# A change to a kernel

A Trainium2 kernel in raw Bass. Each change is traced through the code before it is run; then its result is given, and at the end why.

## The inputs

The reference program's inputs, by name, type and shape:

~~~text
L0_attn_x: float32 [8, 256, 256]
L0_attn_time_decay: float32 [256]
L0_attn_time_first: float32 [256]
L0_attn_time_mix_k: float32 [256]
L0_attn_time_mix_v: float32 [256]
L0_attn_time_mix_r: float32 [256]
L0_attn_Wk: float32 [256, 256]
L0_attn_Wv: float32 [256, 256]
L0_attn_Wr: float32 [256, 256]
L0_attn_Wo: float32 [256, 256]
L0_ffn_gate_w: float32 [8, 256]
L0_ffn_gate_proj: float32 [8, 176, 256]
L0_ffn_up_proj: float32 [8, 176, 256]
L0_ffn_down_proj: float32 [8, 256, 176]
L1_attn_q_w: float32 [256, 256]
L1_attn_q_b: float32 [256]
L1_attn_k_w: float32 [256, 256]
L1_attn_k_b: float32 [256]
L1_attn_v_w: float32 [256, 256]
L1_attn_v_b: float32 [256]
L1_attn_o_w: float32 [256, 256]
L1_attn_o_b: float32 [256]
L1_ffn_w1: float32 [704, 256]
L1_ffn_w2: float32 [704, 256]
L1_ffn_w3: float32 [256, 704]
~~~

## The kernel

This version passes the check below. Parts that the changes do not touch are left out, as marked.

~~~python
from contextlib import ExitStack
import concourse.bass as bass
from concourse import mybir
P = 128
F32 = mybir.dt.float32
F32R = mybir.dt.float32r
U32 = mybir.dt.uint32
I32 = mybir.dt.int32
ALU = mybir.AluOpType
ACT = mybir.ActivationFunctionType
AX_X = mybir.AxisListType.X
B, T, C = 8, 256, 256
KC = C // P
NT = T // P
E, F = 8, 176
# ... lines 16 to 35 left out
NTILE = NTOK // P
# ... lines 37 to 40 left out
FULL_AT = 5
# ... lines 42 to 44 left out
FIRST = -(-(2 * FULL_AT * T - E * (P - 1)) // P)
SECOND = TILES - FIRST
MOST = FULL_AT * T // P
EARLY = FIRST + NT * E - min(NT, MOST) - min(NT, FIRST - MOST)
# ... lines 49 to 63 left out
def build(nc, xT, x, vecs, rows, consts, mask, Wk, Wv, Wr, Wo, gate_w, w_gate, w_up, w_down,
          Wq3, Wk3, Wv3, Wo3, W1, W2, W3, out):
    ctx = ExitStack()
    with ctx:
        def sb(name, shape, dt=F32):
            return ctx.enter_context(nc.sbuf_tensor(name, shape, dt))
        def sem(name):
            return ctx.enter_context(nc.semaphore(name))
        xg = nc.dram_tensor("xg", (ROWS, C), F32, kind="Internal").ap()
        yg = nc.dram_tensor("yg", (TILES * P, C), F32, kind="Internal").ap()
        bank = [ctx.enter_context(nc.psum_tensor(f"bank{i}", [P, 512], F32)) for i in range(8)]
        def halves(i):
            return bank[i][:, :].rearrange("p (k t) -> p k t", k=2)
# ... lines 77 to 91 left out
        before = sb("before", [P, P])
# ... lines 93 to 130 left out
        pos_f = sb("pos_f", [P, NTILE, 2])
# ... lines 132 to 140 left out
        pos = sb("pos", [P, NTILE, 2], U32)
# ... lines 142 to 149 left out
        where1 = sb("where1", [P, 2, FIRST])
# ... lines 151 to 172 left out
        arena = sb("arena", [P, 12800])
# ... lines 174 to 245 left out
        cexp_ok, aexp_ok, bexp_ok, gate_ok, state_ok, cv_ok, d_ok, z_ok, act_step, inv_ok, y_ok = map(
            sem, ("cexp_ok", "aexp_ok", "bexp_ok", "gate_ok", "state_ok", "cv_ok", "d_ok", "z_ok",
                  "act_step", "inv_ok", "y_ok"))
        o1_ok, x1Tp_ok, x1T_ok, lg_ok, route_step, gap_ok, ix_ok, seen1_ok, seen_ok = map(
            sem, ("o1_ok", "x1Tp_ok", "x1T_ok", "lg_ok", "route_step", "gap_ok", "ix_ok", "seen1_ok", "seen_ok"))
        rank_ok, row_ok, pos_ok, odds_ok, topw_ok, scat_ok, scat2_ok = map(
            sem, ("rank_ok", "row_ok", "pos_ok", "odds_ok", "topw_ok", "scat_ok", "scat2_ok"))
# ... lines 253 to 277 left out
        mv_ok = [sem(f"mv{i}_ok") for i in range(4)]
# ... lines 279 to 284 left out
        def chunked(w):
            return w.rearrange("(k p) d -> p k d", p=P)
        def tiles_of(b):
            return slice(NT * b, NT * (b + 1))
        def chunk(d):
            return slice(d * P, (d + 1) * P)
        block = ctx.enter_context(nc.Block())
        @block.sync
        def _(sp):
            sp.dma_start(raw_kvr[:, 0, :, :], chunked(Wk)).then_inc(in_kvr[0], 16)
            sp.dma_start(xs[0][:, :, 1:], xT_v[0]).then_inc(in_xsb[0], 16)
            for j, w in ((1, Wv), (2, Wr)):
                sp.dma_start(raw_kvr[:, j, :, :], chunked(w)).then_inc(in_kvr[j], 16)
            sp.dma_start(xs[1][:, :, 1:], xT_v[1]).then_inc(in_xsb[1], 16)
            sp.dma_start(wo1[:, :, :], chunked(Wo)).then_inc(in_small, 16)
            sp.dma_start(cst[:, :, :], consts).then_inc(in_small, 16)
            sp.dma_start(gw[:, :, :], chunked(gate_w)).then_inc(in_small, 16)
            for b in range(2):
                sp.dma_start(x1[:, tiles_of(b), :], x_v[b]).then_inc(in_x0, 16)
            sp.wait_ge(in_small, 48)
            for b in range(2, B):
                sp.dma_start(x1[:, tiles_of(b), :], x_v[b]).then_inc(in_x, 16)
            def later(b):
                if b < 4:
                    w = (w_gate, w_up)[b - 2]
                    sp.dma_start(gu[:, b - 2, :, :], w.rearrange("p (k n) -> p k n", k=KC)).then_inc(in_gu, 16)
                if b == 4:
                    sp.wait_ge(zero_ok, 2)
                    for c in range(6):
                        sp.dma_start(dn[c * FE:(c + 1) * FE, 0, :, :], dn_v[c]).then_inc(in_dn, 16)
                    for c in range(6, NCH):
                        sp.dma_start(dn[(c - 5) * FE:(c - 4) * FE, 1, :, :], dn_v[c]).then_inc(in_dn, 16)
                if b == 5:
                    for i, w in enumerate((W1, W2)):
                        sp.dma_start(raw12[:, i, :, :], chunked(w)).then_inc(in_w12, 16)
                if b == 6:
                    last = HID // P
                    sp.dma_start(raw3[:, 0:last, :], chunked(W3[0:last * P, :])).then_inc(in_w3, 16)
                    for p0 in (0, LEFT):
                        sp.dma_start(raw3[p0:p0 + LEFT, last, :], W3[last * P:HID, :]).then_inc(in_w3, 16)
                    sp.dma_start(msk[:, :, :], mask).then_inc(in_late, 16)
                    sp.dma_start(wo3[:, :, :], chunked(Wo3)).then_inc(in_late, 16)
            for b in range(2, B):
                sp.wait_ge(xsl_ok, b - 1)
                sp.dma_start(xs[b % 2][:, :, 1:], xT_v[b]).then_inc(in_xsb[b % 2], 16)
                later(b)
            def row(i):
                return sp.value_load(table[0:1, T_BASE + i:T_BASE + i + 1], min_val=0, max_val=ROWS - P)
            def load(i):
# ... lines 334 to 339 stand in the diff
                load(i)
            sp.wait_ge(zero_ok, 1)
            sp.wait_ge(pads_ok, 1)
            for e in range(E):
                r0 = sp.value_load(table[0:1, T_PAD + e:T_PAD + e + 1], min_val=e * REGION, max_val=e * REGION + NTOK)
                sp.dma_start(xg[bass.ds(r0, P), :], zero[:, :]).then_inc(pad_ok, 16)
            sp.wait_ge(table_ok, 2)
            sp.wait_ge(scat2_ok, 16 * 2 * NT * (B - FULL_AT))
            sp.wait_ge(pad_ok, 16 * E)
            for i in range(FIRST, TILES):
                load(i)
                if i == FIRST + 3:
                    sp.dma_start(raw_kv[:, :, 0:C], chunked(Wk3)).then_inc(in_att, 16)
                    sp.dma_start(raw_kv[:, :, C:2 * C], chunked(Wv3)).then_inc(in_att, 16)
                    sp.dma_start(raw_q[:, :, :], chunked(Wq3)).then_inc(in_att, 16)
                    for j in range(3):
                        sp.dma_start(bias_raw[:, j * C:(j + 1) * C],
                                     rows[j:j + 1, :].broadcast_to([P, C])).then_inc(in_bias, 16)
            for b in range(B):
                sp.wait_ge(x_ok[3], b + 1)
                sp.dma_start(out_v[b], x4[b % 2][:, :, :]).then_inc(out_odd if b % 2 else out_even, 16)
            sp.wait_ge(out_even, 16 * (B // 2))
            sp.wait_ge(out_odd, 16 * (B // 2))
        @block.tensor
        def _(pe):
            def product(dst, pairs):
                for i, (l, r) in enumerate(pairs):
                    last = pe.matmul(dst, l, r, start=i == 0, stop=i == len(pairs) - 1)
                return last
            def split(left, right):
                (lh, ll), (rh, rl) = left, right
                return (lh, rh), (lh, rl), (ll, rh)
            def transposes(src, dst):
                for t in range(NT):
                    for k in range(KC):
                        last = pe.transpose(dst[:, k, chunk(t)], src[:, t, chunk(k)], ident)
                return last
            def project(b, j, dst, done):
                if j == 0:
                    pe.wait_ge(xsl_ok, b + 1)
                if b == 0:
                    pe.wait_ge(wlow_ok, j + 1)
                for d in range(KC):
                    last = product(dst[:, d, :], [
                        pair for k in range(KC) for lag in range(2)
                        for pair in split([w[j][:, lag * KC + k, chunk(d)] for w in (wA_hi, wA_lo)],
                                          [s[b % 2][:, k, 1 - lag:1 - lag + T] for s in (xs_hi, xs_lo)])])
                last.then_inc(done, 1)
            def output(b):
                pe.wait_ge(y_ok, b + 1)
                if b == 0:
                    pe.wait_ge(in_small, 48)
                past(pe, r_ok[0], b)
                for t in range(NT):
                    last = product(halves(4)[:, t, :], [(nn[:, k, chunk(t)], wo1[:, k, :]) for k in range(KC)])
                last.then_inc(o1_ok, 1)
            def turn_x1(b):
# ... lines 397 to 400 left out
                transposes(x1[:, tiles_of(b), :], halves(5)).then_inc(x1Tp_ok, 1)
            def logits(b):
                pe.wait_ge(x1T_ok, b + 1)
                past(pe, ix_ok, b)
                if b >= FULL_AT:
                    pe.wait_ge(asked_ok, valid_at[0])
                if b == B - 1:
                    pe.wait_ge(row_ok, b)
                for t in range(NT):
                    last = product(bank[6][:, t * E:(t + 1) * E],
                                   [(x1T[:, k, chunk(t)], gw[:, k, :]) for k in range(KC)])
                last.then_inc(lg_ok, 1)
            def rank_bank(b):
                return bank[7][:, 0:NT * E] if b <= FULL_AT else bank[6][:, 2 * E:2 * E + NT * E]
            def rank(b):
# ... lines 416 to 420 left out
                if b == FULL_AT:
                    pe.wait_ge(table_ok, 1)
                if b > FULL_AT:
# ... lines 424 to 426 left out
                if b == B - 1:
                    pe.wait_ge(seen_ok, B)
                    pe.matmul(bank[6][:, 4 * E:5 * E], ones[:, :], seen[:, B % 2, 0, :], start=True, stop=False)
                    last = pe.matmul(bank[6][:, 4 * E:5 * E], ones[:, :], region_back[:, :], start=False, stop=True)
                last.then_inc(rank_ok, 1)
            def first_total():
                pe.wait_ge(seen_ok, FULL_AT)
                pe.wait_ge(ix_ok, FULL_AT)
                pe.matmul(bank[6][:, 0:E], ones[:, :], seen[:, FULL_AT % 2, 0, :], start=True, stop=False)
                pe.matmul(bank[6][:, 0:E], ones[:, :], region_back[:, :], start=False, stop=True).then_inc(total_ok, 1)
# ... lines 437 to 439 left out
            def tile_rows(j, dst, src):
                pe.wait_ge(asked_ok, where_at[j])
                pe.matmul(dst, ones[:, :], src, start=True, stop=True).then_inc(looked_ok, 1)
            def a_slot(s):
                old, now, new = s - 2, s - 1, s + 1
# ... lines 445 to 447 left out
                if 0 <= old < B:
                    turn_x1(old)
# ... lines 450 to 452 left out
                if 0 <= old < B:
                    logits(old)
                if 0 <= now < B - 1:
                    output(now)
                if old == FULL_AT - 1:
                    rank(old)
# ... lines 459 to 462 left out
                if 0 <= old < FULL_AT - 1:
                    rank(old)
            pe.wait_ge(cleared, 1)
            for i in range(WARM):
                pe.matmul(bank[7][:, 0:P], ones[:, :], ones[:, :], start=True, stop=True)
            for s in range(-1, B - 1):
                a_slot(s)
            def turn(i):
                if i == 0:
                    pe.wait_ge(ku_ok, B)
                pe.wait_ge(xt_in[i % XT_DEPTH], 16 * (i // XT_DEPTH + 1))
                past(pe, xtT_ok, i)
                for k in range(KC):
                    last = pe.transpose(bank[BANK_XT][:, chunk(k)], xt[:, i % XT_DEPTH, chunk(k)], ident)
                last.then_inc(xtp_ok, 1)
            def expert_of(i):
                if i == 0:
                    pe.wait_ge(table_ok, 1)
                if i == FIRST:
                    pe.wait_ge(table_ok, 2)
                return pe.value_load(table[0:1, T_E + i:T_E + i + 1], min_val=0, max_val=E - 1)
            def gate_up(i, e):
                pe.wait_ge(xtT_ok, i + 1)
                past(pe, h_ok, i - 1)
                if i == 0:
                    pe.wait_ge(in_gu, 32)
                    pe.wait_ge(cv_ok, B - 1)
                if i == 1:
                    pe.wait_ge(gate_ok, B)
                w = gu[:, :, :, :].rearrange("p g k (c e j) -> p g k c e j", e=E, j=FE)
                for k in range(KC):
                    last = pe.matmul(bank[BANK_GU[i % 2]][:, 0:2 * F], xtT[:, i % 2, chunk(k)],
                                     w[:, :, k, :, bass.ds(e, 1), :], start=k == 0, stop=k == KC - 1)
                last.then_inc(gu_ok, 1)
            def turn_hidden(i):
                pe.wait_ge(h_ok, i + 1)
                past(pe, hT_ok, i)
                if i == 0:
                    pe.wait_ge(row_ok, FULL_AT + 1)
                for q, c0 in enumerate((0, F - HALF)):
                    last = pe.transpose(bank[BANK_HT][0:HALF, chunk(q)], h[:, i % 2, c0:c0 + HALF], ident)
                last.then_inc(hTp_ok, 1)
            def down(i, e):
                pe.wait_ge(hT_ok, i + 1)
                past(pe, ysb_ok, i)
                if i == 0:
                    pe.wait_ge(in_dn, 16 * NCH)
                    pe.wait_ge(zero_ok, 2)
                    pe.wait_ge(cv_ok, B)
                for q in range(2):
                    last = pe.matmul(bank[BANK_Y][:, 0:C], hT[0:HALF, i % 2, q, :], dn[0:HALF, q, bass.ds(e, 1), :],
                                     start=q == 0, stop=q == 1)
                last.then_inc(ym_ok, 1)
            experts = {}
            def tile_front(i):
                turn_hidden(i)
                if i + 2 < TILES:
                    gate_up(i + 2, experts[i + 2])
                if i + 3 < TILES:
                    experts[i + 3] = expert_of(i + 3)
            def tile_back(i):
                down(i, experts[i])
                if i + 4 < TILES:
                    turn(i + 4)
            def tile(i):
# ... lines 528 to 547 stand in the diff
            logits(B - 2)
            tile_back(1)
            tile_front(2)
            rank(B - 2)
            tile_back(2)
            turn_x1(B - 1)
            tile_front(3)
            logits(B - 1)
            tile_back(3)
            tile_front(4)
            rank(B - 1)
            pe.wait_ge(asked_ok, taken_at)
            pe.matmul(bank[5][:, 0:E], ones[:, :], taken_e[:, :], start=True, stop=True).then_inc(looked_ok, 1)
            tile_back(4)
            tile_front(5)
            tile_order(1, bank[6][:, 0:1])
            tile_back(5)
            tile_front(6)
            tile_rows(1, bank[6][:, 8 * E:8 * E + 2 * SECOND], where2[:, :, :])
            tile_back(6)
            def turn_x2(b):
                pe.wait_ge(x_ok[1], b + 1)
                if b == 0:
                    pe.wait_ge(r_ok[0], B)
                past(pe, anT_ok, b)
                transposes(x2[b % 2], halves(BANK_TURN)).then_inc(x2Tp_ok, 1)
            for i in range(7, TILES):
                tile_front(i)
                if i == 10:
                    pe.wait_ge(wsum_ok, 3)
                    pe.wait_ge(table_ok, 2)
                    pe.matmul(bank[5][:, 0:3], ones[:, :], wsum[:, :], start=True, stop=True).then_inc(gamma_ok, 1)
                if i == EARLY + 9:
                    turn_x2(0)
                tile_back(i)
            pe.wait_ge(xtT_ok, TILES)
            pe.wait_ge(h_ok, TILES)
            pe.wait_ge(ysb_ok, TILES)
            pe.wait_ge(hT_ok, TILES)
            pe.wait_ge(thr_ok, 1)
            def ternary(b, p):
                if p == 0:
                    pe.wait_ge(x3h_ok, b + 1)
                    pe.wait_ge(x3l_ok, b + 1)
                    if b == 0:
                        pe.wait_ge(quant_ok, 5)
                if p < HALF_PIECE:
                    past(pe, fx_ok, PIECES * b)
                if p == HALF_PIECE and b < B - 1:
# ... lines 597 to 664 left out
            def attend(s):
                pe.wait_ge(kvm_ok, s + 1)
                pe.wait_ge(qp_ok, s + 1)
                for t in range(NT):
                    for d in range(KC):
                        last = pe.matmul(bank[t][:, d * KVW:(d + 1) * KVW], qp[:, d, chunk(t)], kvm[:, d, :],
# ... lines 671 to 724 left out
        def _(act):
# ... lines 726 to 769 left out
            def copy_x1T(b):
                act.wait_ge(x1Tp_ok, b + 1)
                past(act, lg_ok, b)
                copy(x1T[:, :, :], halves(5)).then_inc(x1T_ok, 1)
# ... lines 774 to 778 left out
                    act.wait_ge(wdec_ok, 1)
                for k in range(KC):
                    last = act.activation(eA[:, k, 0:T - 1], eA[:, k, 0:T - 1], ACT.Exp, bias=wdec[:, k:k + 1])
                last.then_inc(aexp_ok, 1)
            def gate_exponentials(s):
                act.wait_ge(carg_ok, s + 1)
                act.activation(eC[:, :, :], eC[:, :, :], ACT.Exp).then_inc(cexp_ok, 1)
                act.wait_ge(rp_mm, s + 1)
                past(act, d_ok, s)
                stepped(act.activation(gate[:, :, :], halves(3), ACT.Relu, bias=floor[:, :]))
                act.activation(gate[:, :, :], gate[:, :, :], ACT.Exp, bias=floor[:, :], scale=-1.0).then_inc(gate_ok, 1)
            def odds(b):
                act.wait_ge(route_step, 4 * b + 1)
                past(act, topw_ok, 3 * b)
                for t in range(NT):
                    last = act.activation(gap[:, t:t + 1], mx8[:, t, 0:1], ACT.Exp, bias=mx8[:, t, 1:2], scale=-1.0)
                last.then_inc(odds_ok, 1)
            def gaps(b):
                act.wait_ge(gap_ok, b - GATED + 1)
                act.activation(gap[:, :], gap[:, :], ACT.Tanh, scale=0.5).then_inc(odds_ok, 1)
            def spread(b):
                act.wait_ge(r_ok[0], b + 1)
                past(act, nm_ok[0], b)
                act.activation(mv[:, 0, :, 0], total[:, :], ACT.Copy, scale=-1.0 / C)
                stepped(act.activation(less[:, :], total[:, :], ACT.Copy, scale=-1.0 / (C * ROOT)))
                for t in range(NT):
                    last = act.activation(squares[:, t, :], x1[:, NT * b + t, :], ACT.Square, bias=less[:, t:t + 1],
                                          scale=1.0 / ROOT, accum_out=mv[:, 0, t, 1:2])
                last.then_inc(mv_ok[0], 1)
            def normalise_x1(b):
                normalise(0, x1[:, tiles_of(b), :], x1[:, tiles_of(b), :], b + 1)
            def reciprocal(s):
                act.wait_ge(d_ok, s + 1)
                stepped(act.activation(dd[:, :, :], dd[:, :, :], ACT.Ln))
                act.activation(dd[:, :, :], dd[:, :, :], ACT.Exp, scale=-1.0).then_inc(inv_ok, 1)
            def a_slot(s):
                old, now, new = s - 2, s - 1, s + 1
                if 0 < s < B - 2:
                    xs_high(s + 2)
                if 0 <= s:
                    exponents_high(s)
                if 0 <= old:
                    copy_x1T(old)
                if 0 <= s:
                    gate_exponentials(s)
                if s == 0:
                    xs_high(2)
                keys(new)
                if 0 <= now:
# ... lines 828 to 834 stand in the diff
            for s in range(-1, B - 1):
                a_slot(s)
            def turned(i):
                act.wait_ge(xtp_ok, i + 1)
                past(act, gu_ok, i - 1)
                copy(xtT[:, i % 2, :], bank[BANK_XT][:, 0:C]).then_inc(xtT_ok, 1)
            def silu(i):
                act.wait_ge(gu_ok, i + 1)
                past(act, h_ok, i - 1)
                act.activation(sg[:, i % 2, :], bank[BANK_GU[i % 2]][:, 0:F], ACT.Silu).then_inc(sg_ok, 1)
            def evacuate(i):
                act.wait_ge(ym_ok, i + 1)
                past(act, y_out[i % Y_DEPTH], 16 * (i // Y_DEPTH))
                copy(ysb[:, i % Y_DEPTH, :], bank[BANK_Y][:, 0:C]).then_inc(ysb_ok, 1)
            def store(i):
                act.wait_ge(ysb_ok, i + 1)
                act.dma_start(yg[i * P:(i + 1) * P, :], ysb[:, i % Y_DEPTH, :]).then_inc(y_out[i % Y_DEPTH], 16)
            def tile(i):
                if i + 2 < TILES:
                    silu(i + 2)
                evacuate(i)
                if i + 4 < TILES:
                    turned(i + 4)
                store(i)
            def prepare(i):
                if i == 4:
                    act.wait_ge(in_att, 48)
                    copy(kv_hi[:, 0, :], raw_kv[:, 0, :])
                if i == 5:
                    copy(kv_hi[:, 1, :], raw_kv[:, 1, :]).then_inc(att_hi_ok, 1)
                if i == 6:
                    copy(q_hi[:, :, :], raw_q[:, :, :]).then_inc(att_hi_ok, 1)
                if i == 7:
# ... lines 868 to 881 stand in the diff
            gaps(B - 3)
            normalise_x1(B - 2)
            tile(0)
            copy_x1T(B - 2)
            tile(1)
            gaps(B - 2)
            tile(2)
            normalise_x1(B - 1)
            copy_x1T(B - 1)
            tile(3)
            gaps(B - 1)
            def x2_high(b):
                act.wait_ge(x2Tp_ok, b + 1)
                past(act, qp_mm, b)
                copy(xT_hi[:, :, :], halves(4)).then_inc(x2h_ok, 1)
            for i in range(4, TILES):
                tile(i)
                prepare(i - FIRST)
                if i == EARLY + 7:
                    normalise(1, x2[0], x2[0], 1)
                if i == EARLY + 9:
                    x2_high(0)
            act.preload_act_table_set("exp_and_others")
            def tanh_half(b, p):
                act.wait_ge(f_mm, PIECES * b + p + 1)
                past(act, fl_ok, PIECES * b + (0, -2, 1, 1)[p])
                src = halves(ternary_banks(b, p)[0])
                dst, gate_in = {
                    HALF_PIECE: (fb[0][LEFT:P, 1, :], src[0:LEFT, 0, :]),
                    LAST_PIECE: (fb[0][:, 0, :], src[:, 0, :]),
                }.get(p, (fb[p % 2][:, :, :], src))
                act.activation(dst, gate_in, ACT.Tanh, scale=0.5).then_inc(th_ok, 1)
            def f_high(b, p):
                act.wait_ge(fx_ok, PIECES * b + p + 1)
                past(act, w3_ok, NPAIR * b + (0, -1, 1, 1)[p])
                dst, src = {
                    HALF_PIECE: (fh[LEFT:P, 0, 1, :], fb[0][LEFT:P, 1, :]),
                    LAST_PIECE: (fh[:, 0, 0, :], fb[0][:, 0, :]),
                }.get(p, (fh[:, p % 2, :, :], fb[p % 2][:, :, :]))
                copy(dst, src).then_inc(fh_ok, 1)
            def x3_high(b):
                act.wait_ge(x3Tp_ok, b + 1)
                past(act, f_mm, PIECES * b)
                copy(x3_hi[:, :, :], halves(BANK_TURN)).then_inc(x3h_ok, 1)
            def key_exponents(s):
                act.wait_ge(kp_ok, s + 1)
                past(act, kvs_ok, s)
                act.activation(ek[:, :, :], halves(BANK_K), ACT.Relu, scale=-1.0).then_inc(nk_ok, 1)
                act.wait_ge(nk_ok, s + 1)
# ... lines 931 to 979 left out
        def _(dve):
            stats_done = [0]
            def statistics(i, dst, value):
# ... lines 983 to 991 left out
                last.then_inc(mv_ok[i], 1)
# ... lines 993 to 1080 left out
            def choose(b):
                dve.wait_ge(lg_ok, b + 1)
                past(dve, odds_ok, min(b, GATED))
                lg = bank[6][:, 0:NT * E].rearrange("p (t e) -> p t e", t=NT)
                for t in range(NT):
                    last = dve.max(mx8[:, t, :], lg[:, t, :])
                last.then_inc(route_step, 1)
                dve.wait_ge(route_step, 4 * b + 1)
# ... lines 1089 to 1098 left out
                dve.tensor_tensor(hot[:, tiles_of(b), :, :],
                                  iota8.unsqueeze(1).unsqueeze(1).broadcast_to([P, NT, 2, E]),
                                  ix8[:, tiles_of(b), 0:2].unsqueeze(3).broadcast_to([P, NT, 2, E]),
                                  ALU.is_equal).then_inc(route_step, 1)
                dve.wait_ge(route_step, 4 * b + 2)
                dve.tensor_tensor(hots[:, :, :], hot[:, tiles_of(b), 0, :], hot[:, tiles_of(b), 1, :],
                                  ALU.add).then_inc(route_step, 1)
                dve.wait_ge(route_step, 4 * b + 3)
# ... lines 1107 to 1113 left out
            def positions(b):
                dve.wait_ge(rank_ok, b + 1)
                ranks = bank[7][:, 0:NT * E] if b <= FULL_AT else bank[6][:, 2 * E:2 * E + NT * E]
                dve.tensor_tensor(hot_row[:, :, :, :], hot[:, tiles_of(b), :, :],
# ... lines 1118 to 1120 left out
                dve.tensor_reduce(pos_f[:, tiles_of(b), :], hot_row[:, :, :, :], AX_X, ALU.add).then_inc(route_step, 1)
            def residual(b):
                dve.wait_ge(o1_ok, b + 1)
                dve.wait_ge(*((in_x0, 32) if b < 2 else (in_x, 16 * (B - 2))))
                if b >= B - 2:
                    dve.tensor_tensor(x1[:, tiles_of(b), :], halves(4), x1[:, tiles_of(b), :],
                                      ALU.add).then_inc(r_ok[0], 1)
                    statistics(0, x1[:, tiles_of(b), :], b + 1)
                    return
                past(dve, mv_ok[0], b)
# ... lines 1131 to 1138 left out
                dve.tensor_reduce(pick_l[:, :], ident.rearrange("p (l e) -> p l e", e=E), AX_X, ALU.add).then_inc(pair_step, 1)
                dve.wait_ge(pair_step, 1)
                dve.tensor_tensor(pair_e[:, :], pick_e[:, :], iota8, ALU.mult)
                dve.tensor_tensor(pair_l[:, :], pick_l[:, :], full16[:, :], ALU.mult).then_inc(pair_step, 1)
                dve.wait_ge(pair_step, 2)
                dve.tensor_reduce(pair[:, 0:1], pair_e[:, :], AX_X, ALU.add)
                dve.tensor_reduce(lev0[:, :], pair_l[:, :], AX_X, ALU.add).then_inc(pair_step, 1)
                dve.wait_ge(pair_step, 3)
                dve.tensor_scalar(lev1[:, :], lev0[:, :], 1.0, float(P), ALU.mult, ALU.add)
                dve.scalar_tensor_tensor(pair[:, 1:2], pair[:, 0:1], float(REGION), lev0[:, :], ALU.mult,
                                         ALU.add).then_inc(pair_step, 1)
            def tile_counts(j, counts):
                step = 5 * j
                dve.tensor_tensor(counted[:, j, :], counts, pick_e[:, :], ALU.mult).then_inc(table_step, 1)
                dve.wait_ge(table_step, step + 1)
                dve.tensor_reduce(count[:, j:j + 1], counted[:, j, :], AX_X, ALU.add).then_inc(table_step, 1)
                dve.wait_ge(table_step, step + 2)
            def tile_places(j, where, rank_of):
                step = 5 * j
                dve.wait_ge(looked_ok, order_at[j])
                dve.tensor_copy(order[:, j:j + 1], rank_of).then_inc(table_step, 1)
                dve.tensor_scalar(vals[:, j, :], pair[:, :], valid[:, j:j + 1], None, ALU.mult).then_inc(table_step, 1)
                dve.wait_ge(table_step, step + 4)
                for q in range(2):
                    last = dve.tensor_scalar(where[:, q, :], slot_no[:, 0:(FIRST, SECOND)[j]], order[:, j:j + 1],
                                             vals[:, j, q:q + 1], ALU.is_equal, ALU.mult)
                last.then_inc(asked_ok, 1)
            def tile_table(j, found):
                dve.wait_ge(looked_ok, found_at[j])
                a, n = (0, FIRST)[j], (FIRST, SECOND)[j]
                dve.tensor_copy(table[:, 0:2 * TILES].rearrange("p (q i) -> p q i", q=2)[:, :, a:a + n],
                                found.rearrange("p (q i) -> p q i", q=2)).then_inc(table_ok, 1)
            def first_places():
                dve.wait_ge(total_ok, 1)
                dve.wait_ge(pair_step, pairs_at)
                tile_counts(0, bank[6][:, 0:E])
                dve.tensor_tensor(valid[:, 0:1], count[:, 0:1], lev1[:, :], ALU.is_ge).then_inc(asked_ok, 1)
            def a_slot(s):
                old, now = s - 2, s - 1
                exponents(s)
                differences(s)
                if 0 <= now:
                    finish_y(now)
                if 0 < s < B - 2:
                    xs_low(s + 2)
                states(s)
                if 0 <= old:
                    choose(old)
                if 0 <= now:
# ... lines 1188 to 1193 stand in the diff
                    xs_low(2)
                if 0 <= old < FULL_AT - 1:
                    positions(old)
            for s in range(B - 1):
                a_slot(s)
                if s == 1:
                    pairs()
                    dve.wait_ge(pick_ok, 1)
                    dve.memset(pick[0:1, :].bitcast(F32), 1.0)
                    dve.memset(pick[64:65, :].bitcast(F32), 1.0).then_inc(rows_ok, 1)
            exponents(B - 1)
            dve.wait_ge(asked_ok, valid_at[0])
            tile_places(0, where1, bank[7][:, 4 * E:4 * E + 1])
            differences(B - 1)
            tile_table(0, bank[7][:, 8 * E:8 * E + 2 * FIRST])
            finish_y(B - 2)
            states(B - 1)
            outputs(B - 1)
            choose(B - 3)
            def hidden(i):
                dve.wait_ge(sg_ok, i + 1)
                past(dve, hTp_ok, i - 1)
                dve.tensor_tensor(h[:, i % 2, :], sg[:, i % 2, :], bank[BANK_GU[i % 2]][:, F:2 * F],
                                  ALU.mult).then_inc(h_ok, 1)
            def hidden_turned(i):
                dve.wait_ge(hTp_ok, i + 1)
                past(dve, ym_ok, i - 1)
                dve.tensor_copy(hT[0:HALF, i % 2, :, :],
                                bank[BANK_HT][0:HALF, 0:2 * P].rearrange("p (q t) -> p q t", q=2)).then_inc(hT_ok, 1)
            def token_slots(step):
                def tokens(a):
                    return a.rearrange("p n j -> p (n j)")
                def by_expert(a):
                    return a.unsqueeze(2).broadcast_to([P, 2 * NTILE, E])
                def by_token(a):
                    return a.unsqueeze(1).broadcast_to([P, 2 * NTILE, E])
                def stepped(op):
                    op.then_inc(packed_step, 1)
                past(dve, packed_step, step)
                if step == 0:
                    stepped(dve.tensor_copy(sel[:, :, :], ix8[:, :, 0:2]))
                if step == 1:
                    stepped(dve.scalar_tensor_tensor(rel[:, :], tokens(sel[:, :, :]), -float(REGION), tokens(pos_f[:, :, :]),
                                                     ALU.mult, ALU.add))
                if step == 2:
                    stepped(dve.tensor_tensor(lev_hot[:, :, :], rel[:, :].unsqueeze(2).broadcast_to([P, 2 * NTILE, LEVELS]),
                                              full16[:, :].unsqueeze(1).broadcast_to([P, 2 * NTILE, LEVELS]), ALU.is_ge))
                if step == 3:
                    stepped(dve.tensor_reduce(lev_of[:, :], lev_hot[:, :, :], AX_X, ALU.add))
# ... lines 1243 to 1276 left out
            def prepare(i):
# ... lines 1278 to 1288 left out
                if i == 11:
                    dve.wait_ge(gamma_ok, 1)
                    for q, s in enumerate((0.5, -0.5)):
                        last = dve.tensor_scalar(thr[:, q, :], bank[5][:, 0:3], s / (C * HID), s * GAMMA_EPS, ALU.mult,
# ... lines 1293 to 1351 left out
            dve.scalar_tensor_tensor(taken[:, :], order[:, 0:1], float(FIRST), valid[:, 0:1], ALU.is_lt,
# ... lines 1353 to 1367 left out
            counts = bank[6][:, 4 * E:5 * E]
# ... lines 1369 to 1376 left out
            dve.tensor_copy(done[:, :], bank[5][:, 0:E])
            hidden_turned(5)
            hidden(6)
            tile_places(1, where2, bank[6][:, 0:1])
            hidden_turned(6)
            hidden(7)
            tile_table(1, bank[6][:, 8 * E:8 * E + 2 * SECOND])
# ... lines 1384 to 1439 left out
            def divide(s):
                dve.wait_ge(at_ok, s + 1)
                for t in range(NT):
                    last = dve.tensor_scalar(zr[:, t, :], bank[t][:, P:P + NH], Z_EPS, None, ALU.add)
# ... lines 1444 to 1448 left out
                for t in range(NT):
                    src = bank[t][:, 0:KC * (P + NH)].rearrange("p (k c) -> p k c", k=KC)[:, :, 0:P].rearrange(
# ... lines 1451 to 1504 left out
            dve.memset(vx[:, :, P:P + HK], 1.0).then_inc(ones8_ok, 1)
            for s in range(B + 2):
                c_slot(s)
        @block.gpsimd
        def _(pool):
            devs_done = [0]
            def deviation(i, value):
                devs_done[0] += 2
                pool.wait_ge(mv_ok[i], value)
                past(pool, x_ok[i], value - 1)
                pool.tensor_tensor(ve[:, i, :], mv[:, i, :, 1], eps[:, :], ALU.add).then_inc(dev_step, 1)
                pool.wait_ge(dev_step, devs_done[0] - 1)
                pool.tensor_tensor(rs[:, i, :], ve[:, i, :], neghalf[:, :], ALU.pow).then_inc(dev_step, 1)
                pool.wait_ge(dev_step, devs_done[0])
                if i == 0 and value <= B - 2:
                    pool.tensor_tensor(nm[:, i, :], mv[:, i, :, 0], rs[:, i, :], ALU.mult).then_inc(nm_ok[i], 1)
                    return
                for t in range(NT):
                    last = pool.tensor_scalar(nm[:, i, t:t + 1], mv[:, i, t, 0:1], rs[:, i, t:t + 1], -1.0, ALU.mult,
                                              ALU.mult)
                last.then_inc(nm_ok[i], 1)
            pool.memset(zero[:, :], 0.0).then_inc(zero_ok, 1)
            pool.iota(iota_i[:, 0:E], [[REGION, E]], 0, 0).then_inc(consts_i, 1)
            pool.wait_ge(consts_i, 1)
            pool.tensor_copy(region0[:, :], iota_i[:, 0:E]).then_inc(consts_f, 1)
            pool.wait_ge(consts_f, 1)
            pool.tensor_scalar(region_back[:, :], region0[:, :], -1.0 / P, None, ALU.mult)
            pool.tensor_scalar(seen[:, 0, 0, :], region0[:, :], 1.0 / P, None, ALU.mult).then_inc(consts_f, 1)
            pool.iota(iota_i[:, 0:16], [[P, 16]], 0, 0).then_inc(consts_i, 1)
            pool.wait_ge(consts_i, 2)
            pool.tensor_copy(full16[:, :], iota_i[:, 0:16]).then_inc(consts_f, 1)
            pool.wait_ge(consts_f, 3)
            pool.iota(iota_i[:, :], [[1, TILES]], 0, 0).then_inc(consts_i, 1)
            pool.wait_ge(consts_i, 3)
            pool.tensor_copy(slot_no[:, :], iota_i[:, :]).then_inc(consts_f, 1)
            pool.memset(dn[0:FE, 1, :, :], 0.0).then_inc(zero_ok, 1)
            pool.memset(pick[:, :].bitcast(F32), 0.0).then_inc(pick_ok, 1)
            pool.wait_ge(cleared, 1)
            pool.affine_select(before[:, :], ones[:, :], [[1, P]], ALU.is_gt, 0.0, 0, -1).then_inc(before_ok, 1)
            def weights(b):
                pool.wait_ge(odds_ok, b + 1)
                if b >= GATED:
                    for j, w in enumerate((-0.5, 0.5)):
                        pool.tensor_scalar(topw[:, tiles_of(b), j], gap[:, :], w, 0.5, ALU.mult,
                                           ALU.add).then_inc(topw_ok, 1 + j)
                    return
                pool.tensor_scalar(topw[:, tiles_of(b), 1], gap[:, :], 1.0, None, ALU.add).then_inc(topw_ok, 1)
                pool.wait_ge(topw_ok, 3 * b + 1)
                pool.tensor_tensor(topw[:, tiles_of(b), 0], topw[:, tiles_of(b), 1], negone[:, :], ALU.pow).then_inc(topw_ok, 1)
# ... lines 1554 to 1561 stand in the diff
                    for j in range(2):
                        pool.indirect_dma_start(
# ... lines 1564 to 1577 stand in the diff
            last.then_inc(att_lo_ok, 1)
            pool.wait_ge(att_hi_ok, 2)
            pool.tensor_tensor(q_lo[:, :, :], raw_q[:, :, :], q_hi[:, :, :].bitcast(F32), ALU.subtract)\
                .then_inc(att_lo_ok, 1)
            def gather(b):
                past(pool, r_ok[1], b - 1)
                source = yg[0:EARLY * P, :] if b == 0 else yg
                for t in range(NT):
                    n = NT * b + t
                    for j in range(2):
                        pool.indirect_dma_start(
                            out=yy[b % 2][:, t, j, :], out_offset=None, in_=source,
                            in_offset=bass.IndirectOffsetOnAxis(ap=ypos[:, n, j:j + 1], axis=0)).then_inc(got[b % 2], 16)
            def stored(n):
                for i in range(Y_DEPTH):
                    pool.wait_ge(y_out[i], 16 * len(range(i, n, Y_DEPTH)))
            pool.wait_ge(ypos_ok, 1)
            pool.wait_ge(att_lo_ok, 2)
            stored(EARLY)
            gather(0)
            deviation(1, 1)
            stored(TILES)
            gather(1)
            gather(2)
            for s in range(B + 2):
                if s >= 2:
                    deviation(3, s - 1)
                if s + 1 < B:
                    deviation(1, s + 2)
                if s + 3 < B:
                    gather(s + 3)
                if s < B:
                    deviation(2, s + 1)
def kernel(**inputs):
    import numpy as np
    import concourse.bacc as bacc
    from concourse.bass_utils import run_bass_kernel_spmd
    a = {k: np.asarray(v) for k, v in inputs.items()}
    f32 = np.float32
    def turned(w):
        return np.ascontiguousarray(w.T)
    def by_channel(w):
        t = w.reshape(E, NCH, FE, KC, P).transpose(4, 3, 1, 0, 2)
        return np.ascontiguousarray(t).reshape(P, KC * NCH * P)
    vec = np.stack([a["L0_attn_time_mix_k"], a["L0_attn_time_mix_v"], a["L0_attn_time_mix_r"],
                    a["L0_attn_time_first"], a["L0_attn_time_decay"], a["L1_attn_q_b"]], axis=-1)
    consts = np.zeros((P, 2, P), f32)
    consts[:, 0, :] = np.eye(P, dtype=f32)
    consts[:, 1, :] = np.repeat(np.arange(E, dtype=f32), FE)
# ... lines 1627 to 1630 left out
    arrays = {
# ... lines 1632 to 1637 left out
        "Wk": turned(a["L0_attn_Wk"]), "Wv": turned(a["L0_attn_Wv"]), "Wr": turned(a["L0_attn_Wr"]),
        "Wo": turned(a["L0_attn_Wo"]),
        "gate_w": turned(a["L0_ffn_gate_w"]),
# ... lines 1641 to 1644 left out
        "Wq3": turned(a["L1_attn_q_w"]), "Wk3": turned(a["L1_attn_k_w"]), "Wv3": turned(a["L1_attn_v_w"]),
        "Wo3": turned(a["L1_attn_o_w"]),
        "W1": turned(a["L1_ffn_w1"]), "W2": turned(a["L1_ffn_w2"]), "W3": turned(a["L1_ffn_w3"]),
# ... lines 1648 to 1655 left out
~~~

## The check

Each version is built for the chip and then run in the instruction-level simulator with its race detector on. The run must end, and the outputs must be finite and agree with the reference within bounds. A version can fail by a data race, a semaphore race, a deadlock, NaN or inf, wrong values, a read of memory that it has not written, or a refusal by the build. The simulator fills memory that was never written with NaN and refuses most reads of bytes that still belong to an earlier tile. The race detector takes semaphore waits and drains, with what follows from them, as order. Queue order serves between TensorE's matmuls and transposes, except in the row-tile case below; on another engine it does not order a compute instruction's write after an earlier compute instruction's read, whatever the distance. It also counts as data races, when nothing orders them, two engines on one PSUM bank and 32-partition quadrant, reads included; two matmuls from different row tiles of one tiling mode into one bank and quadrant; and two Pool instructions in which different Q7 cores both read or both write the same 16 partitions, the cores being counted from each operand's start partition. A wait on an engine's compute instruction covers its earlier compute instructions. Most reads of SBUF or PSUM bytes last written under another tensor's name are refused, padding included.

## Change 1, to the kernel above

~~~diff
--- before.py
+++ after.py
@@ -334,6 +334,7 @@
                 past(sp, xtp_ok, i - XT_DEPTH + 1)
                 r0 = row(i)
                 sp.dma_start(xt[:, i % XT_DEPTH, :], xg[bass.ds(r0, P), :]).then_inc(xt_in[i % XT_DEPTH], 16)
+            sp.wait_ge(mv_ok[0], B - 2)
             sp.wait_ge(table_ok, 1)
             sp.wait_ge(scat_ok, 16 * 2 * NT * FULL_AT)
             for i in range(FIRST):
@@ -528,20 +529,20 @@
                 tile_front(i)
                 tile_back(i)
             tile_order(0, bank[7][:, 4 * E:4 * E + 1])
+            tile_rows(0, bank[7][:, 8 * E:8 * E + 2 * FIRST], where1[:, :, :])
+            output(B - 2)
             turn_x1(B - 3)
-            tile_rows(0, bank[7][:, 8 * E:8 * E + 2 * FIRST], where1[:, :, :])
-            logits(B - 3)
-            output(B - 2)
             for i in range(3):
                 experts[i] = expert_of(i)
             turn(0)
+            logits(B - 3)
             turn(1)
             gate_up(0, experts[0])
             turn(2)
             gate_up(1, experts[1])
-            turn(3)
             rank(B - 3)
             output(B - 1)
+            turn(3)
             tile(0)
             turn_x1(B - 2)
             tile_front(1)
@@ -828,7 +829,7 @@
                     spread(now)
                 if 0 <= old:
                     odds(old)
-                if 0 <= now:
+                if 0 <= now < B - 3:
                     normalise_x1(now)
                 if 0 <= s:
                     reciprocal(s)
@@ -868,14 +869,15 @@
                     act.wait_ge(in_bias, 48)
                     copy(bias_hi[:, :], bias_raw[:, :])
                     copy(biases[0:64, :], bias_raw[0:64, :]).then_inc(bias_hi_ok, 1)
-            copy_x1T(B - 3)
             exponents_high(B - 1)
             gate_exponentials(B - 1)
+            normalise_x1(B - 3)
+            copy_x1T(B - 3)
             turned(0)
             turned(1)
-            turned(2)
             reciprocal(B - 1)
             act.preload_act_table_set("silu_and_others")
+            turned(2)
             silu(0)
             silu(1)
             turned(3)
@@ -1188,6 +1190,9 @@
                     residual(now)
                 if old == FULL_AT - 1:
                     positions(old)
+                    dve.wait_ge(pos_ok, old)
+                    dve.wait_ge(route_step, 4 * old + 4)
+                    dve.tensor_copy(pos[:, tiles_of(old), :], pos_f[:, tiles_of(old), :]).then_inc(pos_ok, 1)
                     first_places()
                 outputs(s)
                 if s == 0:
@@ -1554,8 +1559,9 @@
                 pool.wait_ge(topw_ok, 3 * b + 2)
                 pool.tensor_tensor(topw[:, tiles_of(b), 1], topw[:, tiles_of(b), 0], gap[:, :], ALU.mult).then_inc(topw_ok, 1)
             def scatter(b):
-                pool.wait_ge(route_step, 4 * b + 4)
-                pool.tensor_copy(pos[:, tiles_of(b), :], pos_f[:, tiles_of(b), :]).then_inc(pos_ok, 1)
+                if b != FULL_AT - 1:
+                    pool.wait_ge(route_step, 4 * b + 4)
+                    pool.tensor_copy(pos[:, tiles_of(b), :], pos_f[:, tiles_of(b), :]).then_inc(pos_ok, 1)
                 pool.wait_ge(x_ok[0], b + 1)
                 pool.wait_ge(pos_ok, b + 1)
                 for n in range(NT * b, NT * (b + 1)):
@@ -1564,14 +1570,16 @@
                             out=xg, out_offset=bass.IndirectOffsetOnAxis(ap=pos[:, n, j:j + 1], axis=0),
                             in_=x1[:, n, :], in_offset=None).then_inc(scat_ok if b < FULL_AT else scat2_ok, 16)
             for s in range(B + 2):
+                if s - 2 == FULL_AT - 1:
+                    scatter(s - 2)
+                    deviation(0, s)
+                    weights(s - 2)
+                    continue
                 if 0 <= s - 1 < B:
                     deviation(0, s)
-                if 0 <= s - 2 != FULL_AT - 1:
+                if 0 <= s - 2:
                     weights(s - 2)
-                if 0 <= s - 2:
                     scatter(s - 2)
-                if s - 2 == FULL_AT - 1:
-                    weights(s - 2)
             pool.wait_ge(att_hi_ok, 1)
             for k in range(KC):
                 last = pool.tensor_tensor(kv_lo[:, k, :], raw_kv[:, k, :], kv_hi[:, k, :].bitcast(F32), ALU.subtract)
~~~

### Trace

1. The diff, in order.
 - SP: adds `sp.wait_ge(mv_ok[0], B - 2)` before the first loads of `xt`.
 - PE: `tile_rows(0)` and `output(B - 2)` (bank 4) move before `turn_x1(B - 3)` (bank 5). `logits(B - 3)` (bank 6) moves after `turn(0)`. `turn(3)` moves after `rank(B - 3)` and `output(B - 1)`.
 - ACT `a_slot`: `normalise_x1(now)` runs only for now < 5.
 - ACT tail: `normalise_x1(5)` and `copy_x1T(5)` follow `gate_exponentials(7)`. `turned(2)` follows `reciprocal(7)` and the silu preload.
 - DVE: writes `pos` for batch 4 and increments `pos_ok`.
 - Pool `scatter`: batch 4 skips that copy.
 - Pool loop: at s = 6 the order is scatter(4), deviation(0, 6), weights(4).

2. Constants. B = 8, NT = 2, FULL_AT = 5. FIRST = ceil(1544/128) = 13, MOST = 10, and EARLY = 13 + 16 - 2 - 2 = 25. None of these change.

3. Pool loop by hand.
 - s = 0: nothing runs. s = 1: deviation(0, 1). s = 2: deviation(0, 2), weights(0), scatter(0).
 - s = 5: deviation(0, 5), weights(3), scatter(3).
 - s = 6: scatter(4), deviation(0, 6), weights(4), then `continue`.
 - s = 7: deviation(0, 7), weights(5), scatter(5). s = 9: weights(7), scatter(7).
 Every batch appears once in each role, so the increments of `nm_ok[0]`, `topw_ok` and `scat_ok` keep their totals.

4. `pos_ok` now has two incrementing engines. Can a wait be met by the wrong one? Pool supplies 1 to 4. DVE executes `dve.wait_ge(pos_ok, old)` with old = 4 before its increment, so DVE's is the fifth. Pool's sixth comes in scatter(5), after `pool.wait_ge(pos_ok, b + 1)` with value 5 in scatter(4). The increments form a chain, and no semaphore race follows.

5. Does DVE read a finished `pos_f`? `positions(4)` ends with the `tensor_reduce` that increments `route_step`. `choose` gives three per batch and `positions` one, so batch 4 ends at 20. The added `dve.wait_ge(route_step, 4 * old + 4)` waits for 20. The Trainium skill (VectorE: DVE Perf Modes) warns that the DRAIN does not make a same-engine read after write safe, and this wait supplies what is needed. The fp32 to U32 copy goes SBUF to SBUF on integer values below 2^24, which VectorE can do. The DMA descriptors read `pos` behind Pool's wait for 5. Batch slices of `pos` are disjoint.

6. Is there a cycle at s = 6? scatter(4) waits for `x_ok[0]` 5, from `normalise_x1(4)` in ACT slot 5, where 4 < 5 still holds. It also waits for `pos_ok` 5 from DVE slot 6. Before that copy DVE needs scatter(3), rank(4), and `residual(5)`, which waits for `mv_ok[0]` 5 if `past` skips or waits as its uses suggest. None needs deviation(0, 6) or weights(4). ACT's `odds(4)` needs `topw_ok` 12, from weights(3). No cycle appears.

7. What did the old order give SP? Previously deviation(0, 6), with its wait for `mv_ok[0]` 6, stood before scatter(4) on Pool, so `scat_ok` at full count implied that ACT's spread(5) had finished. With scatter(4) first that implication is lost, and `xt` may share the arena with something spread touches; the placement lines are left out. The added SP wait for `mv_ok[0]` 6 restores exactly that order. The other old implication, `x_ok[0]` 5, still comes through scatter(4).

8. Can that SP wait be met by another increment? ACT gives 1 to 6 in spread(0..5); DVE's `statistics` gives 7 and 8 inside residual(6) and residual(7). DVE residual(6) stands after `choose(B - 3)`, since no call precedes it in the printed sequence. choose(5) waits for `lg_ok` 6, hence logits(5), `x1T_ok` 6, and ACT's `copy_x1T(5)`, which is behind spread(5). Only ACT's six increments can meet it. That path does not need output(6) to follow logits(5).

9. PE moved output(6). It needs `y_ok` 7, from `finish_y(6)`. DVE reaches that after `tile_table(0)`, which needs `looked_ok` from `tile_rows(0)`, now just ahead on PE. It also needs reciprocal(6) at the end of ACT slot 6. Bank 4 was last read by residual(5), and `past(pe, r_ok[0], 6)` covers it. Order and bank both close.

10. ACT tail against PE. `turn_x1(5)` now follows output(6). Its own waits are left out; its data need normalise_x1(5), which needs `nm_ok[0]` 6 and ACT to pass gate_exponentials(7). That asks for `rp_mm` 8, `carg_ok` 8 and `d_ok` 7. The order fits DVE's exponents(7) and differences(7) standing before `finish_y(B - 2)`; the definitions of both are left out. Then copy_x1T(5) needs `x1Tp_ok` 6, which PE gives with no dependence on a later ACT step.

11. turn(0) before logits(5): is an ACT or DVE reader of the reused bank now uncovered? `ku_ok` 8 is waited for. Furthermore output(6)'s `y_ok` 7 covers reciprocal(6), so all ACT work of slot 6 is behind it, as much as `x1T_ok` 6 gave of the slots. turn(0) needs `xt_in`, from SP, after table_ok 1, scatter(4) and mv 6, none of which depends on choose(5). `expert_of` waits for `table_ok` 1, already reached through `y_ok` 7.

12. logits(5) writes bank 6 after `asked_ok` at `valid_at[0]` and `ix_ok` 5, so DVE's count read of bank 6 and choose(4) are over. rank(5) writes bank 7 after `table_ok` 1, so DVE's reads there are over too.

13. Moved turn(3) and turned(2). PE: turn(0), logits(5), turn(1), gate_up(0), turn(2), gate_up(1), rank(5), output(7), turn(3). ACT: turned(0), turned(1), reciprocal(7), turned(2), silu(0), silu(1), turned(3). turn(2) needs `xtT_ok` 2 and gate_up(1) needs 2, both met by turned(1). output(7) needs `y_ok` 8, from finish_y(7), which needs reciprocal(7), before turned(3). If hidden(0) or hidden(1) stands before finish_y(7) on DVE, it needs only silu(0) or silu(1). Slot 0 of `xtT` is rewritten by turned(2) behind `gu_ok` 1.

14. gaps(5) now depends on output(7) through turned(3). Does output(7) need gaps(5)? It asks for residual(6) and finish_y(7). Deviation(0, 7) precedes weights(5) on Pool, so statistics get their Pool partner without gaps(5). DVE's order there is left out, yet logits(6) and everything for batch 6 come after output(7) on PE in both versions. No printed line closes a loop.

15. Activation tables: reciprocal's Ln and Exp stay before the silu preload, and turned(2) is only a copy. The Trainium skill (ScalarE: Activation LUTs) lists copy in every set.

16. Weighing: no fault is found. The riskiest new accesses are the `xt` loads once Pool's order changed, closed by `sp.wait_ge(mv_ok[0], B - 2)`, and DVE's `pos` write, closed by its `route_step` and `pos_ok` waits. What remains is an unseen wait in the left-out DVE sequence or in `turn_x1`. The forecast is a pass.

Verdict before the run: it passes the check (chance of passing: 84 in 100).

### Result

The version passed the check. It also gave the right result on a Trainium2 chip.

## Why change 1 passed

A near version failed with a data race:

~~~text
RaceCondition: Single-core race (core 0)
WRITE(arena) without proper synchronization with prior op WRITE(arena) which is Activation instruction #146, but this WRITE is only synchronized with Activation instructions through #143. The current op is SDMA packets on HWDGE queue of SP (qSPDynamicHW) engines 0,1,2,3,4,5,6,7,8,9,10,11,12,13,14,15 (#44 on engine 0).
Prior Instruction I-5133 : ACT Activation wait:S[act_step]>=19 out=[dt.float32@arena_set+512:[[12800, 128], [1, 256]], dt.float32@mv_set+1:[[16, 128], [1, 1]]] in=[dt.float32@x1_set+2560:[[4096, 128], [1, 256]], dt.float32@less_set:[[2, 128], [1, 1]], 0.0625, 0] func=ActivationFunctionType.Square 
[cut]
~~~

From that version to this one:

~~~diff
--- before.py
+++ after.py
@@ -335,4 +335,5 @@
                 r0 = row(i)
                 sp.dma_start(xt[:, i % XT_DEPTH, :], xg[bass.ds(r0, P), :]).then_inc(xt_in[i % XT_DEPTH], 16)
+            sp.wait_ge(mv_ok[0], B - 2)
             sp.wait_ge(table_ok, 1)
             sp.wait_ge(scat_ok, 16 * 2 * NT * FULL_AT)
~~~

The risky place is `arena`: the near version's message shows that an SP DMA writes bytes of it that ACT had written. The near version's message names an ACT Square whose input starts at `x1_set+2560`. With 256 floats per token tile that is tile 10, so the instruction is `spread(5)` with t = 0, writing `squares`. The other party is a DMA on SP's queue, very likely one of the `xt` loads from `for i in range(FIRST): load(i)`, although the message prints only the queue.

In the kernel before, Pool ran `deviation(0, 6)`, which waits for `mv_ok[0]` at 6, before `scatter(4)`. SP's wait for the full `scat_ok` count therefore covered `spread(5)`. Now `scatter(4)` goes first and asks only for `x_ok[0]` and `pos_ok` at 5. Without another wait SP is ordered behind ACT only "through #143", while the Square is #146.

`sp.wait_ge(mv_ok[0], B - 2)` waits for 6, the increment on the last Square of `spread(5)`. The deciding rule comes from the check: a wait on an engine's compute instruction covers its earlier compute instructions, so both Squares are ordered before the load. Increments 7 and 8 come from DVE's `statistics`, behind `logits(5)` and so behind `spread(5)`, and cannot meet the wait early.

The trace in hindsight. The forecast was right. Step 7 decided it: it saw that `scat_ok` no longer implied the end of `spread(5)`, and that the SP wait restores it; step 8 closed the wait against foreign increments. Only a side remark in step 14 is false: not everything for batch 6 comes after output(7) on PE, since output(6) stands before it in both versions; `turn_x1(6)`, `logits(6)` and `rank(6)` do come after, and the conclusion does not change. Step 7 left the sharing of `arena` as a possibility, because the placement lines are left out; the near version's message confirms it. Steps 9, 10 and 14 leaned on left-out waits and DVE order, and the pass settles that no deadlock or race follows there in this build. Step 8 took the place of `residual(6)` from the absence of an earlier printed call.

To carry over. When a queue's steps are reordered so that one signals earlier, list what its old predecessors' waits also guaranteed to the signal's readers, and check that each reader reusing shared memory is still ordered behind that work, by a wait of its own or through another signal that it waits for.
